# A change to a kernel

A Trainium2 kernel in raw Bass. Each change is traced through the code before it is run; then its result is given, and at the end why.

## The inputs

The reference program's inputs, by name, type and shape:

~~~text
dense_ctx: float32 [2048, 16]
ids: int32 [2048, 32]
tbl_0: float32 [12500, 16]
tbl_1: float32 [1000, 16]
tbl_2: float32 [1250, 16]
tbl_3: float32 [1000, 16]
tbl_4: float32 [1000, 16]
tbl_5: float32 [12500, 16]
tbl_6: float32 [1250, 16]
tbl_7: float32 [125000, 16]
tbl_8: float32 [125000, 16]
tbl_9: float32 [12500, 16]
tbl_10: float32 [12500, 16]
tbl_11: float32 [1000, 16]
tbl_12: float32 [1250, 16]
tbl_13: float32 [125000, 16]
tbl_14: float32 [1250, 16]
tbl_15: float32 [125000, 16]
tbl_16: float32 [1250, 16]
tbl_17: float32 [125000, 16]
tbl_18: float32 [1000, 16]
tbl_19: float32 [1250, 16]
tbl_20: float32 [1250, 16]
tbl_21: float32 [1250, 16]
tbl_22: float32 [1250, 16]
tbl_23: float32 [1000, 16]
tbl_24: float32 [1000, 16]
tbl_25: float32 [1250, 16]
tbl_26: float32 [12500, 16]
tbl_27: float32 [125000, 16]
tbl_28: float32 [12500, 16]
tbl_29: float32 [125000, 16]
tbl_30: float32 [125000, 16]
tbl_31: float32 [125000, 16]
W_top1: float32 [512, 512]
b_top1: float32 [512]
W_top2: float32 [512, 256]
b_top2: float32 [256]
W_top3: float32 [256, 1]
~~~

## The kernel

This version passes the check below. Lines that stand in the diff are not repeated here, as marked.

~~~python
from contextlib import ExitStack
import concourse.bass as bass
from concourse import mybir
P = 128
B, F, D = 2048, 32, 16
N_DENSE, H1, H2 = 16, 512, 256
N_PAIRS = F * (F - 1) // 2
TILES = B // P
HALF_TILES = TILES // 2
WRAP = F // 2
# ... lines 11 to 19 stand in the diff
I32 = mybir.dt.int32
ALU = mybir.AluOpType
ACT = mybir.ActivationFunctionType
# ... lines 23 to 38 stand in the diff
    for k in range(1, F // 2 + 1):
        for i in range(F if k < F // 2 else F // 2):
            a, b = sorted((FIELDS[i], FIELDS[(i + k) % F]))
            rows.append(a * (2 * F - a - 1) // 2 + b - a - 1)
    return rows + list(range(N_PAIRS, N_PAIRS + N_DENSE))
def dlrm_tower(nc, dense, ids, small_ids, ids_dram, w1_rows, tables, w1, b1, w2, b2, w3, out):
    with ExitStack() as ctx:
        def sb(name, shape, dt=F32):
            return ctx.enter_context(nc.sbuf_tensor(name, shape, dt))
        def sem(name):
# ... lines 49 to 59 stand in the diff
        last_onehot = sb("last_onehot", [ROWS, 2, 2, B], BF16)
        looked_up = sb("looked_up", [P, B], BF16)
        add_parts = sb("add_parts", [P, 2 * D], BF16)
        prod = sb("prod", [P, CHUNKS, P * D])
        ids_int = prod[:, 0:2, :].bitcast(I32)
# ... lines 65 to 73 stand in the diff
        w3_sb = sb("w3_sb", [P, H2 // P])
        b1_sb = sb("b1_sb", [P, H1 // P])
        b2_sb = sb("b2_sb", [P, H2 // P])
        rows_sb = sb("rows_sb", [P, CHUNKS], I32)
        ident = sb("ident", [P, P])
        bank = ctx.enter_context(nc.psum_tensor("bank", [P, 8, 512], F32))
        Z_BANK, H1_BANK, H2_BANK, Y_BANK = 0, 2, 4, 6
        LOOK_BANK, SMALL_BANK = 2, 6
        ids_loaded = sem("ids_loaded")
        rows_loaded = sem("rows_loaded")
        w1_loaded = sem("w1_loaded")
        w_loaded = sem("w_loaded")
        dense_loaded = [sem(f"dense_loaded{i}") for i in range(2)]
        ident_zeroed = sem("ident_zeroed")
        ident_ready = sem("ident_ready")
        row_of_made = sem("row_of_made")
        rows_ready = sem("rows_ready")
        add_parts_steps = sem("add_parts_steps")
        tab_cleared = sem("tab_cleared")
        parts_cleared = sem("parts_cleared")
        tab_loaded = [sem(f"tab_loaded{i}") for i in range(2)]
        ids_rows_loaded = sem("ids_rows_loaded")
        ids_rows_converted = sem("ids_rows_converted")
        ids_stored = sem("ids_stored")
        first_ids_loaded = [sem(f"first_ids_loaded{i}") for i in range(2)]
        first_ids = sem("first_ids")
        pair_ids_loaded = [sem(f"pair_ids_loaded{i}") for i in range(2)]
        first_part = sem("first_part")
        second_part = sem("second_part")
        rests = sem("rests")
        onehot_made = sem("onehot_made")
        onehot_used = sem("onehot_used")
        squared = sem("squared")
        last_made = sem("last_made")
        looked = sem("looked")
        look_copied = sem("look_copied")
        parts_added = sem("parts_added")
        small_copied = sem("small_copied")
        gathered = [sem(f"gathered{i}") for i in range(HALF_TILES)]
        prod_ready = sem("prod_ready")
        turned = sem("turned")
        last_prod = sem("last_prod")
        z_last_ready = sem("z_last_ready")
        z_copied = sem("z_copied")
        h1_ready = sem("h1_ready")
        h1_done = sem("h1_done")
        h2_ready = sem("h2_ready")
        h2_done = sem("h2_done")
        y_ready = sem("y_ready")
# ... lines 123 to 137 stand in the diff
            for i in range(2):
                load_table(i, tab_loaded[0])
            for i in range(2):
# ... lines 141 to 153 stand in the diff
            for t in range(2):
                sp.dma_start(z_last[:, t, LAST:P], dense_v[:, t, :]).then_inc(dense_loaded[t], 16)
            sp.dma_start(w2_sb[:], w2.rearrange("(c p) n -> p c n", p=P)).then_inc(w_loaded, 16)
# ... lines 157 to 176 stand in the diff
        def _(pool):
            nc.gpsimd.memset(ident[:], 0.0).then_inc(ident_zeroed, 1)
            pool.wait_ge(ident_zeroed, 1)
# ... lines 180 to 186 stand in the diff
                v = add_parts[:].rearrange("p (t d) -> p t d", t=2)
                nc.gpsimd.affine_select(out=v, in_=v, compare_op=ALU.not_equal, fill=1.0, base=-k * D,
                                        pattern=[[-HALF, 2], [-1, D]], channel_multiplier=1
                                        ).then_inc(add_parts_steps, 1)
            pool.wait_ge(ids_loaded, 16)
            def gather(t):
                s = t % HALF_TILES
                if t >= HALF_TILES:
                    pool.wait_ge(gathered[s], 16 * len(LARGE))
                for pos, f in enumerate(LARGE, WRAP):
                    nc.gpsimd.indirect_dma_start(
                        emb[:, t, pos * D:(pos + 1) * D], None, tables[f],
                        bass.IndirectOffsetOnAxis(ap=idx[:, t, f:f + 1], axis=0)).then_inc(gathered[s], 16)
            for t in range(TILES):
                gather(t)
                if t == 0:
                    pool.wait_ge(rows_loaded, 16)
                    for c in range(CHUNKS):
                        nc.gpsimd.indirect_dma_start(
                            w1_sb[:, c, :], None, w1,
                            bass.IndirectOffsetOnAxis(ap=rows_sb[:, c:c + 1], axis=0)).then_inc(w1_loaded, 16)
        @block.vector
        def _(dve):
            nc.vector.memset(y[:, 1:2], 0.0).then_inc(turned, CHUNKS - 1)
# ... lines 211 to 223 stand in the diff
                nc.vector.tensor_tensor(t, t, parts[:, slot, :, :, 0:D], ALU.subtract).then_inc(rests, 1)
            def third_part(q, slot):
# ... lines 226 to 256 stand in the diff
                e = emb[:, bass.ds(t, 1), 0:F * D].to_broadcast([P, ks, F * D])
                w = emb[:, bass.ds(t, 1), k0 * D:(k0 + F) * D].to_broadcast([P, ks, F * D])
                shifted = bass.AP(tensor=w.tensor, offset=w.offset, ap=[w.ap[0], [D, ks], w.ap[2]])
                return nc.vector.tensor_tensor(
                    prod[:, c, 0:ks * F * D].rearrange("p (k x) -> p k x", k=ks), e, shifted, ALU.mult)
            with dve.Fori(0, 2) as half:
                dve.wait_ge(small_copied, 2 * PAIRS - 1 + half)
                for s in range(HALF_TILES):
                    t = half * HALF_TILES + s
                    dve.wait_ge(gathered[s], (half + 1) * 16 * len(LARGE))
                    products(t, CHUNKS - 1)
                    half_way = (CHUNK - 1) * F * D
                    nc.vector.tensor_tensor(prod[:, CHUNKS - 1, half_way:LAST * D],
                                            emb[:, bass.ds(t, 1), 0:F * D // 2].rearrange("p a x -> p (a x)"),
                                            emb[:, bass.ds(t, 1), F * D // 2:F * D].rearrange("p a x -> p (a x)"),
                                            ALU.mult).then_inc(last_prod, 1)
                    dve.wait_ge(turned, 3 * t + 1)
                    products(t, 0).then_inc(prod_ready, 1)
                    dve.wait_ge(last_prod, t + 1)
                    nc.vector.tensor_reduce(z_last[:, s % 2, 0:LAST],
                                            prod[:, CHUNKS - 1, 0:LAST * D].rearrange("p (a d) -> p a d", d=D),
                                            AX.X, ALU.add).then_inc(z_last_ready, 1)
                    dve.wait_ge(turned, 3 * t + 2)
                    products(t, 1).then_inc(prod_ready, 1)
                    dve.wait_ge(turned, 3 * t + 3)
                    products(t, 2).then_inc(prod_ready, 1)
                    dve.wait_ge(z_last_ready, t + 1)
        @block.tensor
        def _(pe):
            def sum_chunk(t, s, c):
                pe.wait_ge(prod_ready, 3 * t + c + 1)
                v = prod[:, c, :].rearrange("p (a d) -> p d a", d=D)
                for d in range(D):
                    mm = nc.tensor.matmul(bank[:, Z_BANK + s % 2, c * P:(c + 1) * P], v[:, d, :], ident[:],
                                          start=(d == 0), stop=(d == D - 1), is_transpose=True)
                mm.then_inc(turned, 1)
            def turn_last(t, s):
                pe.wait_ge(z_last_ready, t + 1)
                pe.wait_ge(dense_loaded[s % 2], (t - s % 2) * 8 + 16)
# ... lines 296 to 361 stand in the diff
                    for t in range(HALF_TILES):
                        mm = nc.tensor.matmul(bank[:, SMALL_BANK + h, t * 2 * D:(t + 1) * 2 * D],
                                              looked_up[:, bass.ts(h * HALF_TILES + t, P)], add_parts[:],
                                              start=True, stop=True)
# ... lines 366 to 443 stand in the diff
                    for k in (0, F * D):
                        c = nc.scalar.copy(
# ... lines 446 to 451 stand in the diff
            act.wait_ge(rests, 1)
# ... lines 453 to 482 stand in the diff
    from concourse.bass_utils import run_bass_kernel_spmd
    nc = bacc.Bacc("TRN2", target_bir_lowering=False, num_devices=1)
    arrays = {}
    def given(name, a):
        a = np.ascontiguousarray(a)
        arrays[name] = a
        return nc.dram_tensor(name, a.shape, mybir.dt.from_np(a.dtype), kind="ExternalInput").ap()
    rows = np.array(mlp_input_rows(), np.int32).reshape(CHUNKS, P).T
    tables = [given(f"tbl_{f}", inputs[f"tbl_{f}"]) for f in range(F)]
    assert [inputs[f"tbl_{f}"].shape[0] for f in range(F)] == VOCABS
    small_ids = np.asarray(inputs["ids"]).T[SMALL]
    args = dict(small_ids=given("small_ids", small_ids), dense=given("dense", inputs["dense_ctx"]), ids=given("ids", inputs["ids"]),
                w1_rows=given("w1_rows", rows), tables=tables)
    for short, name in (("w1", "W_top1"), ("w2", "W_top2")):
        args[short] = given(short, inputs[name])
    for short, name in (("b1", "b_top1"), ("b2", "b_top2"), ("w3", "W_top3")):
        args[short] = given(short, np.asarray(inputs[name]).reshape(-1, P).T)
    args["ids_dram"] = nc.dram_tensor("ids_half_dram", (PAIRS, 2 * B), F16, kind="Internal").ap()
    out = nc.dram_tensor("y_out", (B, 1), F32, kind="ExternalOutput").ap()
    dlrm_tower(nc, out=out, **args)
    r = run_bass_kernel_spmd(nc, [arrays], core_ids=[0])
    return r.results[0]["y_out"]
~~~

## The check

Each version is built for the chip and then run in the instruction-level simulator with its race detector on. The run must end, and the outputs must be finite and agree with the reference within bounds. A version can fail by a data race, a semaphore race, a deadlock, NaN or inf, wrong values, a read of memory that it has not written, or a refusal by the build. The simulator fills memory that was never written with NaN and refuses most reads of bytes that still belong to an earlier tile. The race detector takes semaphore waits and drains, with what follows from them, as order. Queue order serves between TensorE's matmuls and transposes, except in the row-tile case below; on another engine it does not order a compute instruction's write after an earlier compute instruction's read, whatever the distance. It also counts as data races, when nothing orders them, two engines on one PSUM bank and 32-partition quadrant, reads included; two matmuls from different row tiles of one tiling mode into one bank and quadrant; and two Pool instructions in which different Q7 cores both read or both write the same 16 partitions, the cores being counted from each operand's start partition. A wait on an engine's compute instruction covers its earlier compute instructions. Most reads of SBUF or PSUM bytes last written under another tensor's name are refused, padding included.

## Change 1, to the kernel above

~~~diff
--- before.py
+++ after.py
@@ -11,9 +11,6 @@
 CHUNK = P // F
 CHUNKS = (N_PAIRS + N_DENSE) // P
 LAST = N_PAIRS - (CHUNKS - 1) * P
-GROUP = 2
-GROUPS = TILES // GROUP
-GB = GROUP * P
 F32 = mybir.dt.float32
 BF16 = mybir.dt.bfloat16
 F16 = mybir.dt.float16
@@ -23,16 +20,17 @@
 AX = mybir.AxisListType
 VOCABS = [12500, 1000, 1250, 1000, 1000, 12500, 1250, 125000, 125000, 12500, 12500, 1000, 1250, 125000, 1250, 125000,
           1250, 125000, 1000, 1250, 1250, 1250, 1250, 1000, 1000, 1250, 12500, 125000, 12500, 125000, 125000, 125000]
-SMALL = sorted(sorted(range(F), key=lambda f: VOCABS[f])[:WRAP], key=lambda f: -VOCABS[f])
+SMALL = [f for f in range(F) if VOCABS[f] == 1250] + [f for f in range(F) if VOCABS[f] == 1000][:6]
 LARGE = [f for f in range(F) if f not in SMALL]
 FIELDS = SMALL + LARGE
-SLICES = 10
-ROWS = max(VOCABS[f] for f in SMALL) // SLICES
-SHORT = sum(VOCABS[f] < ROWS * SLICES for f in SMALL)
+ROWS = 125
 PAIRS = len(SMALL) // 2
 PARTS = 3
 HALF = 64
-OWN = SLICES - 1
+SLICES = [VOCABS[SMALL[2 * q]] // ROWS for q in range(PAIRS)]
+OWN = [n - 1 for n in SLICES]
+MOST = max(SLICES)
+LONG = SLICES.count(MOST)
 RING = 3
 def mlp_input_rows():
     rows = []
@@ -49,11 +47,11 @@
             return ctx.enter_context(nc.semaphore(name))
         emb = sb("emb", [P, TILES, (F + WRAP) * D])
         idx = sb("idx", [P, TILES, F], I32)
-        tab = sb("tab", [ROWS, 2 * PAIRS, SLICES, D])
-        parts = sb("parts", [ROWS, 2, 2, SLICES, HALF], BF16)
-        row_of = sb("row_of", [ROWS, SLICES])
-        row_of_int = sb("row_of_int", [ROWS, SLICES], I32)
-        minus_row = sb("minus_row", [ROWS, 1])
+        tab = sb("tab", [ROWS, 2 * PAIRS, MOST, D])
+        parts = sb("parts", [ROWS, 2, 2, MOST, HALF], BF16)
+        row_of_int = sb("row_of_int", [ROWS, 2, MOST], I32)
+        row_of = sb("row_of", [ROWS, 2, MOST])
+        minus_row = sb("minus_row", [ROWS, 2])
         one = sb("one", [ROWS, 1])
         ids_half = sb("ids_half", [P, 2, 2, B], F16)
         onehot = sb("onehot", [ROWS, RING, 2, B], BF16)
@@ -65,9 +63,9 @@
         ids_rows = prod[0:2 * PAIRS, 2, :].bitcast(I32)
         ids_rows_half = prod[0:2 * PAIRS, 3, 0:B // 2].bitcast(F16)
         z_last = sb("z_last", [P, 2, P])
-        zT = sb("zT", [P, 2, CHUNKS, GB])
-        h1T = sb("h1T", [P, H1 // P, GB])
-        h2T = sb("h2T", [P, H2 // P, GB])
+        zT = sb("zT", [P, 2, CHUNKS, P])
+        h1T = sb("h1T", [P, H1 // P, P])
+        h2T = sb("h2T", [P, H2 // P, P])
         y = sb("y", [1, B])
         w1_sb = sb("w1_sb", [P, CHUNKS, H1])
         w2_sb = sb("w2_sb", [P, H1 // P, H2])
@@ -123,15 +121,19 @@
         y_copied = sem("y_copied")
         stored = sem("stored")
         dense_v = dense.rearrange("(t p) m -> p t m", p=P)
+        def own_before(q):
+            return OWN[0] * q if not isinstance(q, int) else sum(OWN[:q])
         def tile_turned(t):
             return (CHUNKS - 1) * (t + 2)
+        def ring_place(q, c):
+            return (c + (sum(OWN[LONG:q]) if isinstance(q, int) and q > LONG else 0)) % RING
         block = ctx.enter_context(nc.Block())
         @block.sync
         def _(sp):
             def load_table(i, loaded):
-                rows = VOCABS[SMALL[i]] // SLICES
-                sp.dma_start(tab[0:rows, i, :, :].rearrange("p c d -> p (c d)"),
-                             tables[SMALL[i]].rearrange("(p c) d -> p (c d)", c=SLICES)).then_inc(loaded, 16)
+                n = SLICES[i // 2]
+                sp.dma_start(tab[:, i, 0:n, :].rearrange("p c d -> p (c d)"),
+                             tables[SMALL[i]].rearrange("(p c) d -> p (c d)", c=n)).then_inc(loaded, 16)
             def load_pair_ids(q, slot):
                 sp.dma_start(ids_half[:, slot, :, :].rearrange("p i b -> p (i b)"),
                              ids_dram[bass.ds(q, 1), :].to_broadcast([P, 2 * B])).then_inc(pair_ids_loaded[slot], 16)
@@ -141,13 +143,10 @@
                 sp.dma_start(ids_int[:, i, :], small_ids[i:i + 1, :].to_broadcast([P, B])
                              ).then_inc(first_ids_loaded[i], 16)
             sp.dma_start(ids_rows, small_ids).then_inc(ids_rows_loaded, 16)
-            for i in range(2, 2 * PAIRS - SHORT):
+            for i in range(2, 2 * PAIRS):
                 load_table(i, tab_loaded[1])
             sp.wait_ge(ids_rows_converted, 1)
             sp.dma_start(ids_dram.rearrange("q (i b) -> (q i) b", i=2), ids_rows_half).then_inc(ids_stored, 16)
-            sp.wait_ge(tab_cleared, 1)
-            for i in range(2 * PAIRS - SHORT, 2 * PAIRS):
-                load_table(i, tab_loaded[1])
             sp.wait_ge(ids_stored, 16)
             load_pair_ids(1, 1)
             sp.dma_start(rows_sb[:], w1_rows).then_inc(rows_loaded, 16)
@@ -157,20 +156,23 @@
             sp.dma_start(w3_sb[:], w3).then_inc(w_loaded, 16)
             sp.dma_start(b1_sb[:], b1).then_inc(w_loaded, 16)
             sp.dma_start(b2_sb[:], b2).then_inc(w_loaded, 16)
-            with sp.Fori(1, PAIRS // 2) as j:
+            def next_pair_ids(q, slot):
+                sp.wait_ge(onehot_made, 2 * own_before(q - 1))
+                sp.nop(nofuse=True)
+                sp.wait_ge(last_made, 2 * (q - 1))
+                sp.nop(nofuse=True)
+                load_pair_ids(q, slot)
+            with sp.Fori(1, LONG // 2 + 1) as j:
                 for slot in range(2):
-                    q = 2 * j + slot
-                    sp.wait_ge(onehot_made, 2 * OWN * (q - 1))
-                    sp.nop(nofuse=True)
-                    sp.wait_ge(last_made, 2 * (q - 1))
-                    sp.nop(nofuse=True)
-                    load_pair_ids(q, slot)
+                    next_pair_ids(2 * j + slot, slot)
+            for q in range(LONG + 1, PAIRS):
+                next_pair_ids(q, q % 2)
             with sp.Fori(1, TILES // 2) as j:
                 for s in range(2):
                     sp.wait_ge(turned, tile_turned(2 * j + s - 2))
                     sp.dma_start(z_last[:, s, LAST:P], dense_v[:, bass.ds(2 * j + s, 1), :]
                                  ).then_inc(dense_loaded[s], 16)
-            sp.wait_ge(y_copied, GROUPS)
+            sp.wait_ge(y_copied, TILES)
             sp.dma_start(out.rearrange("b o -> o b"), y[:]).then_inc(stored, 16)
             sp.wait_ge(stored, 16)
         @block.gpsimd
@@ -180,7 +182,9 @@
             nc.gpsimd.affine_select(out=ident[:], in_=ident[:], compare_op=ALU.not_equal, fill=1.0, base=0,
                                     pattern=[[-1, P]], channel_multiplier=1).then_inc(ident_ready, 1)
             nc.gpsimd.memset(one[:], 1.0)
-            nc.gpsimd.iota(row_of_int[:], pattern=[[1, SLICES]], base=0, channel_multiplier=SLICES).then_inc(row_of_made, 1)
+            for k, n in enumerate((SLICES[0], SLICES[-1])):
+                nc.gpsimd.iota(row_of_int[:, k, :], pattern=[[1, MOST]], base=0, channel_multiplier=n
+                               ).then_inc(row_of_made, 1)
             nc.gpsimd.memset(add_parts[:], 0.0).then_inc(add_parts_steps, 1)
             for k in range(PARTS):
                 pool.wait_ge(add_parts_steps, k + 1)
@@ -211,13 +215,13 @@
             nc.vector.memset(y[:, 2:3], 0.0).then_inc(z_copied, 2)
             nc.vector.memset(y[:, 3:4], 0.0).then_inc(h1_done, 2)
             nc.vector.memset(y[:, 4:5], 0.0).then_inc(onehot_used, RING)
-            short = 2 * PAIRS - SHORT
-            nc.vector.memset(tab[P - 32:ROWS, short:, :, :], 0.0).then_inc(tab_cleared, 1)
+            nc.vector.memset(tab[:, 2 * LONG:, SLICES[-1]:, :], 0.0).then_inc(tab_cleared, 1)
             nc.vector.memset(parts[:, :, :, :, PARTS * D:], 0.0).then_inc(parts_cleared, 1)
-            dve.wait_ge(row_of_made, 1)
+            dve.wait_ge(row_of_made, 2)
             nc.vector.tensor_copy(row_of[:], row_of_int[:]).then_inc(rows_ready, 1)
-            nc.vector.tensor_scalar(minus_row[:], row_of_int[:, OWN:SLICES], -1.0, None, ALU.mult
-                                    ).then_inc(rows_ready, 1)
+            for k, n in enumerate((SLICES[0], SLICES[-1])):
+                nc.vector.tensor_scalar(minus_row[:, k:k + 1], row_of_int[:, k, n - 1:n], -1.0, None, ALU.mult
+                                        ).then_inc(rows_ready, 1)
             def rest_after_first(q, slot):
                 dve.wait_ge(first_part, q + 1)
                 t = tab[:, bass.ds(2 * q, 2), :, :]
@@ -226,31 +230,39 @@
                 dve.wait_ge(second_part, q + 1)
                 nc.vector.tensor_tensor(parts[:, slot, :, :, 2 * D:3 * D], tab[:, bass.ds(2 * q, 2), :, :],
                                         parts[:, slot, :, :, D:2 * D], ALU.subtract).then_inc(rests, 1)
-            def onehots(q, slot, prefetch):
-                for c in range(OWN):
-                    dve.wait_ge(onehot_used, OWN * q + c + 1)
+            def onehot_of(q, slot, c, i, n):
+                long = 0 if n == MOST else 1
+                nc.vector.tensor_scalar(onehot[:, ring_place(q, c), i, :], ids_half[0:ROWS, slot, i, :],
+                                        row_of[:, long, c:c + 1], None, ALU.is_equal).then_inc(onehot_made, 1)
+            def onehots(q, slot, n, start=0):
+                more = not isinstance(q, int) or q < PAIRS - 1
+                for c in range(start, n - 1):
+                    dve.wait_ge(onehot_used, own_before(q) + c + 1)
                     for i in range(2):
-                        nc.vector.tensor_scalar(onehot[:, c % RING, i, :], ids_half[0:ROWS, slot, i, :],
-                                                row_of[:, c:c + 1], None, ALU.is_equal).then_inc(onehot_made, 1)
-                    if prefetch and c == OWN // 2:
+                        onehot_of(q, slot, c, i, n)
+                    if more and c == n // 2 - 1:
                         rest_after_first(q + 1, 1 - slot)
-                    if prefetch and c == OWN - 1:
+                    if more and c == n - 2:
                         third_part(q + 1, 1 - slot)
             rest_after_first(0, 0)
             for i in range(2):
                 dve.wait_ge(first_ids_loaded[i], 16)
                 nc.vector.tensor_copy(ids_half[:, 0, i, :], ids_int[:, i, :]).then_inc(first_ids, 1)
-            third_part(0, 0)
-            dve.wait_ge(rows_ready, 2)
-            dve.wait_ge(first_ids, 2)
-            onehots(0, 0, True)
-            with dve.Fori(0, PAIRS // 2 - 1) as j:
+                if i == 0:
+                    third_part(0, 0)
+                    dve.wait_ge(rows_ready, 3)
+                dve.wait_ge(first_ids, i + 1)
+                for c in range(RING):
+                    onehot_of(0, 0, c, i, SLICES[0])
+            onehots(0, 0, SLICES[0], start=RING)
+            with dve.Fori(0, (LONG - 1) // 2) as j:
                 dve.wait_ge(pair_ids_loaded[1], 16 * j + 16)
-                onehots(2 * j + 1, 1, True)
+                onehots(2 * j + 1, 1, MOST)
                 dve.wait_ge(pair_ids_loaded[0], 16 * j + 16)
-                onehots(2 * j + 2, 0, True)
-            dve.wait_ge(pair_ids_loaded[1], 16 * (PAIRS // 2))
-            onehots(PAIRS - 1, 1, False)
+                onehots(2 * j + 2, 0, MOST)
+            for q in range(LONG, PAIRS):
+                dve.wait_ge(pair_ids_loaded[q % 2], 16 * ((q + 1) // 2))
+                onehots(q, q % 2, SLICES[q])
             def products(t, c):
                 k0 = 1 + c * CHUNK
                 ks = CHUNK if c < CHUNKS - 1 else CHUNK - 1
@@ -296,66 +308,68 @@
                 c = CHUNKS - 1
                 nc.tensor.matmul(bank[:, Z_BANK + s % 2, c * P:(c + 1) * P], z_last[:, s % 2, :], ident[:],
                                  start=True, stop=True, is_transpose=True)
-            def layer1(g, half, n):
-                pe.wait_ge(h1_done, 4 * g + n + 1)
+            def layer1(t, place, n):
+                pe.wait_ge(h1_done, 4 * t + n + 1)
                 for c in range(CHUNKS):
-                    mm = nc.tensor.matmul(bank[:, H1_BANK + n % 2, 0:GB], w1_sb[:, c, n * P:(n + 1) * P],
-                                          zT[:, half, c, :], start=(c == 0), stop=(c == CHUNKS - 1))
+                    mm = nc.tensor.matmul(bank[:, H1_BANK + n % 2, 0:P], w1_sb[:, c, n * P:(n + 1) * P],
+                                          zT[:, place, c, :], start=(c == 0), stop=(c == CHUNKS - 1))
                 mm.then_inc(h1_ready, 1)
-            def layer2(g, m):
+            def layer2(t, m):
                 if m == 0:
-                    pe.wait_ge(h1_done, 4 * g + 4 + 2)
+                    pe.wait_ge(h1_done, 4 * t + 4 + 2)
                 for c in range(H1 // P):
-                    mm = nc.tensor.matmul(bank[:, H2_BANK + m, 0:GB], w2_sb[:, c, m * P:(m + 1) * P],
+                    mm = nc.tensor.matmul(bank[:, H2_BANK + m, 0:P], w2_sb[:, c, m * P:(m + 1) * P],
                                           h1T[:, c, :], start=(c == 0), stop=(c == H1 // P - 1))
                 mm.then_inc(h2_ready, 1)
-            def layer3(g):
-                pe.wait_ge(h2_done, 2 * g + 2)
+            def layer3(t):
+                pe.wait_ge(h2_done, 2 * t + 2)
                 for c in range(H2 // P):
-                    mm = nc.tensor.matmul(bank[0:1, Y_BANK, 0:GB], w3_sb[:, c:c + 1],
+                    mm = nc.tensor.matmul(bank[0:1, Y_BANK, 0:P], w3_sb[:, c:c + 1],
                                           h2T[:, c, :], start=(c == 0), stop=(c == H2 // P - 1))
                 mm.then_inc(y_ready, 1)
-            def group(g, half, mlp):
-                prev = 1 - half
-                t = 2 * g
+            def tile(t, place):
+                mlp = not isinstance(t, int) or t > 0
                 pe.wait_ge(z_copied, t + 1)
-                sum_chunk(t, 0, 0)
+                sum_chunk(t, place, 0)
                 if mlp:
                     pe.wait_ge(z_copied, t + 2)
-                    layer1(g - 1, prev, 0)
-                turn_last(t, 0)
-                sum_chunk(t, 0, 1)
+                    layer1(t - 1, 1 - place, 0)
+                    layer1(t - 1, 1 - place, 1)
+                turn_last(t, place)
                 if mlp:
-                    layer1(g - 1, prev, 1)
-                sum_chunk(t, 0, 2)
+                    layer1(t - 1, 1 - place, 2)
+                    layer1(t - 1, 1 - place, 3)
+                sum_chunk(t, place, 1)
                 if mlp:
-                    layer1(g - 1, prev, 2)
-                pe.wait_ge(z_copied, t + 2)
-                sum_chunk(t + 1, 1, 0)
+                    layer2(t - 1, 0)
+                    layer2(t - 1, 1)
+                sum_chunk(t, place, 2)
                 if mlp:
-                    layer1(g - 1, prev, 3)
-                turn_last(t + 1, 1)
-                sum_chunk(t + 1, 1, 1)
-                if mlp:
-                    layer2(g - 1, 0)
-                    layer2(g - 1, 1)
-                sum_chunk(t + 1, 1, 2)
-                if mlp:
-                    layer3(g - 1)
-            def look_up(q, slot):
+                    layer3(t - 1)
+            def look_up(q, slot, n):
                 pe.wait_ge(rests, 2 * q + 2)
-                for c in range(SLICES):
-                    if c < OWN:
-                        pe.wait_ge(onehot_made, 2 * (OWN * q + c) + 2)
+                for c in range(n):
+                    if c == n - 1:
+                        pe.wait_ge(last_made, 2 * q + 2)
+                    elif isinstance(q, int) and q == 0 and c < RING:
+                        pe.wait_ge(onehot_made, RING + c + 1)
                     else:
-                        pe.wait_ge(last_made, 2 * q + 2)
-                    for g in range(4):
-                        for i in range(2):
-                            hot = onehot[:, c % RING, i, :] if c < OWN else last_onehot[:, slot, i, :]
-                            mm = nc.tensor.matmul(bank[i * HALF:(i + 1) * HALF, LOOK_BANK + g, :],
-                                                  parts[:, slot, i, c, :], hot[:, g * 512:(g + 1) * 512],
-                                                  start=(c == 0), stop=(c == SLICES - 1))
-                    mm.then_inc(onehot_used if c < OWN else looked, 1)
+                        pe.wait_ge(onehot_made, 2 * (own_before(q) + c) + 2)
+                    for h in range(2):
+                        if c == 0 and (not isinstance(q, int) or q > 0):
+                            pe.wait_ge(look_copied, 2 * q - 1 + h)
+                        for g in (2 * h, 2 * h + 1):
+                            for i in range(2):
+                                hot = onehot[:, ring_place(q, c), i, :] if c < n - 1 else last_onehot[:, slot, i, :]
+                                mm = nc.tensor.matmul(bank[i * HALF:(i + 1) * HALF, LOOK_BANK + g, :],
+                                                      parts[:, slot, i, c, :], hot[:, g * 512:(g + 1) * 512],
+                                                      start=(c == 0), stop=(c == n - 1))
+                        if c == n - 1:
+                            mm.then_inc(looked, 1)
+                        elif h == 1:
+                            mm.then_inc(onehot_used, 1)
+                    if c == 1 and (not isinstance(q, int) or q > 0):
+                        whole(q - 1)
             def whole(q):
                 for h in range(2):
                     pe.wait_ge(look_copied, 2 * q + 1 + h)
@@ -366,78 +380,66 @@
                     mm.then_inc(parts_added, 1)
             pe.wait_ge(parts_cleared, 1)
             pe.wait_ge(add_parts_steps, 1 + PARTS)
-            with pe.Fori(0, PAIRS // 2) as j:
-                for slot in range(2):
-                    look_up(2 * j + slot, slot)
-                    whole(2 * j + slot)
+            look_up(0, 0, SLICES[0])
+            with pe.Fori(0, (LONG - 1) // 2) as j:
+                look_up(2 * j + 1, 1, MOST)
+                look_up(2 * j + 2, 0, MOST)
+            for q in range(LONG, PAIRS):
+                look_up(q, q % 2, SLICES[q])
+            whole(PAIRS - 1)
             pe.wait_ge(ident_ready, 1)
-            group(0, 0, False)
+            tile(0, 0)
             pe.wait_ge(w1_loaded, 16 * CHUNKS)
             pe.wait_ge(w_loaded, 64)
-            with pe.Fori(0, GROUPS // 2 - 1) as j:
-                group(2 * j + 1, 1, True)
-                group(2 * j + 2, 0, True)
-            group(GROUPS - 1, 1, True)
+            with pe.Fori(0, TILES // 2 - 1) as j:
+                tile(2 * j + 1, 1)
+                tile(2 * j + 2, 0)
+            tile(TILES - 1, 1)
             pe.wait_ge(z_copied, TILES + 2)
-            for n in range(4):
-                layer1(GROUPS - 1, 1, n)
-            for m in range(2):
-                layer2(GROUPS - 1, m)
-            layer3(GROUPS - 1)
+            for n in range(H1 // P):
+                layer1(TILES - 1, 1, n)
+            for m in range(H2 // P):
+                layer2(TILES - 1, m)
+            layer3(TILES - 1)
         @block.scalar
         def _(act):
-            def copy_z(t, half, s):
+            def copy_z(t, place):
                 act.wait_ge(turned, tile_turned(t))
-                nc.scalar.copy(zT[:, half, :, s * P:(s + 1) * P],
-                               bank[:, Z_BANK + s, :].rearrange("p (c b) -> p c b", c=CHUNKS)
+                nc.scalar.copy(zT[:, place, :, :],
+                               bank[:, Z_BANK + place, :].rearrange("p (c b) -> p c b", c=CHUNKS)
                                ).then_inc(z_copied, 1)
-            def relu1(g, n):
-                act.wait_ge(h1_ready, 4 * g + n + 1)
-                nc.scalar.activation(h1T[:, n, :], bank[:, H1_BANK + n % 2, 0:GB], ACT.Relu,
+            def relu1(t, n):
+                act.wait_ge(h1_ready, 4 * t + n + 1)
+                nc.scalar.activation(h1T[:, n, :], bank[:, H1_BANK + n % 2, 0:P], ACT.Relu,
                                      bias=b1_sb[:, n:n + 1]).then_inc(h1_done, 1)
-            def relu2(g, m):
-                act.wait_ge(h2_ready, 2 * g + m + 1)
-                nc.scalar.activation(h2T[:, m, :], bank[:, H2_BANK + m, 0:GB], ACT.Relu,
+            def relu2(t, m):
+                act.wait_ge(h2_ready, 2 * t + m + 1)
+                nc.scalar.activation(h2T[:, m, :], bank[:, H2_BANK + m, 0:P], ACT.Relu,
                                      bias=b2_sb[:, m:m + 1]).then_inc(h2_done, 1)
-            def copy_y(g):
-                act.wait_ge(y_ready, g + 1)
-                nc.scalar.copy(y[0:1, bass.ts(g, GB)], bank[0:1, Y_BANK, 0:GB]).then_inc(y_copied, 1)
-            def group(g, half):
-                relu1(g - 1, 0)
-                relu1(g - 1, 1)
-                copy_z(2 * g, half, 0)
-                relu1(g - 1, 2)
-                relu1(g - 1, 3)
-                relu2(g - 1, 0)
-                relu2(g - 1, 1)
-                copy_z(2 * g + 1, half, 1)
-                copy_y(g - 1)
+            def copy_y(t):
+                act.wait_ge(y_ready, t + 1)
+                act.nop(nofuse=True)
+                nc.scalar.copy(y[0:1, bass.ts(t, P)], bank[0:1, Y_BANK, 0:P]).then_inc(y_copied, 1)
+            def tile(t, place):
+                for n in range(H1 // P):
+                    relu1(t - 1, n)
+                for m in range(H2 // P):
+                    relu2(t - 1, m)
+                copy_z(t, place)
+                copy_y(t - 1)
             def first(q, slot):
                 nc.scalar.copy(parts[:, slot, :, :, 0:D], tab[:, bass.ds(2 * q, 2), :, :]).then_inc(first_part, 1)
             def second(q, slot):
                 nc.scalar.copy(parts[:, slot, :, :, D:2 * D], tab[:, bass.ds(2 * q, 2), :, :]
                                ).then_inc(second_part, 1)
-            def square(q, slot, i):
+            def square(q, slot, i, long):
                 nc.scalar.activation(last_onehot[:, slot, i, :], ids_half[0:ROWS, slot, i, :], ACT.Square,
-                                     bias=minus_row[:]).then_inc(squared, 1)
+                                     bias=minus_row[:, long:long + 1]).then_inc(squared, 1)
             def last_hot(q, slot, i):
                 act.wait_ge(squared, 2 * q + i + 1)
                 nc.scalar.activation(last_onehot[:, slot, i, :], last_onehot[:, slot, i, :], ACT.Relu,
                                      bias=one[:], scale=-1.0).then_inc(last_made, 1)
-            def pair(q, slot, ids_count):
-                if ids_count is not None:
-                    first(q + 1, 1 - slot)
-                    act.wait_ge(pair_ids_loaded[1 - slot], ids_count)
-                    square(q + 1, 1 - slot, 0)
-                    square(q + 1, 1 - slot, 1)
-                    last_hot(q + 1, 1 - slot, 0)
-                    act.wait_ge(rests, 2 * q + 3)
-                    last_hot(q + 1, 1 - slot, 1)
-                    second(q + 1, 1 - slot)
-                act.wait_ge(looked, q + 1)
-                for h in range(2):
-                    nc.scalar.copy(looked_up[:, h * B // 2:(h + 1) * B // 2].rearrange("p (g b) -> p g b", g=2),
-                                   bank[:, LOOK_BANK + 2 * h:LOOK_BANK + 2 * h + 2, :]).then_inc(look_copied, 1)
+            def small_to_emb(q):
                 for h in range(2):
                     act.wait_ge(parts_added, 2 * q + h + 1)
                     act.nop(nofuse=True)
@@ -446,6 +448,24 @@
                             emb[:, h * HALF_TILES:(h + 1) * HALF_TILES, bass.ds(2 * D * q + k, 2 * D)],
                             bank[:, SMALL_BANK + h, 0:HALF_TILES * 2 * D].rearrange("p (t x) -> p t x", t=HALF_TILES))
                     c.then_inc(small_copied, 1)
+            def ahead(q, slot, ids_count, long):
+                first(q, slot)
+                act.wait_ge(pair_ids_loaded[slot], ids_count)
+                square(q, slot, 0, long)
+                square(q, slot, 1, long)
+                last_hot(q, slot, 0)
+                act.wait_ge(rests, 2 * q + 1)
+                last_hot(q, slot, 1)
+                second(q, slot)
+            def copy_looked(q):
+                for h in range(2):
+                    act.wait_ge(looked, 2 * q + h + 1)
+                    nc.scalar.copy(looked_up[:, h * B // 2:(h + 1) * B // 2].rearrange("p (g b) -> p g b", g=2),
+                                   bank[:, LOOK_BANK + 2 * h:LOOK_BANK + 2 * h + 2, :]).then_inc(look_copied, 1)
+            def pair(q, slot, ids_count, long):
+                ahead(q + 1, 1 - slot, ids_count, long)
+                small_to_emb(q - 1)
+                copy_looked(q)
             act.dma_start(idx[:], ids.rearrange("(t p) f -> p t f", p=P)).then_inc(ids_loaded, 16)
             act.wait_ge(tab_loaded[0], 32)
             first(0, 0)
@@ -453,30 +473,39 @@
             second(0, 0)
             act.wait_ge(ids_rows_loaded, 16)
             nc.scalar.copy(ids_rows_half, ids_rows).then_inc(ids_rows_converted, 1)
-            act.wait_ge(rows_ready, 2)
-            act.wait_ge(first_ids, 2)
-            square(0, 0, 0)
-            square(0, 0, 1)
+            act.wait_ge(rows_ready, 3)
+            for i in range(2):
+                act.wait_ge(first_ids, i + 1)
+                square(0, 0, i, 0)
+            act.wait_ge(tab_loaded[1], 16 * (2 * PAIRS - 2))
+            act.wait_ge(tab_cleared, 1)
+            first(1, 1)
             last_hot(0, 0, 0)
+            act.wait_ge(rests, 3)
             last_hot(0, 0, 1)
-            act.wait_ge(tab_loaded[1], 16 * (2 * PAIRS - 2))
-            pair(0, 0, 16)
-            with act.Fori(0, PAIRS // 2 - 1) as j:
-                pair(2 * j + 1, 1, 16 * j + 16)
-                pair(2 * j + 2, 0, 16 * j + 32)
-            pair(PAIRS - 1, 1, None)
+            second(1, 1)
+            act.wait_ge(pair_ids_loaded[1], 16)
+            square(1, 1, 0, 0)
+            square(1, 1, 1, 0)
+            last_hot(1, 1, 0)
+            last_hot(1, 1, 1)
+            copy_looked(0)
+            for q in range(1, PAIRS - 1):
+                pair(q, q % 2, 16 * ((q + 2) // 2), 0 if q + 1 < LONG else 1)
+            small_to_emb(PAIRS - 2)
+            copy_looked(PAIRS - 1)
+            small_to_emb(PAIRS - 1)
             act.wait_ge(w_loaded, 64)
-            copy_z(0, 0, 0)
-            copy_z(1, 0, 1)
-            with act.Fori(0, GROUPS // 2 - 1) as j:
-                group(2 * j + 1, 1)
-                group(2 * j + 2, 0)
-            group(GROUPS - 1, 1)
-            for n in range(4):
-                relu1(GROUPS - 1, n)
-            for m in range(2):
-                relu2(GROUPS - 1, m)
-            copy_y(GROUPS - 1)
+            copy_z(0, 0)
+            with act.Fori(0, TILES // 2 - 1) as j:
+                tile(2 * j + 1, 1)
+                tile(2 * j + 2, 0)
+            tile(TILES - 1, 1)
+            for n in range(H1 // P):
+                relu1(TILES - 1, n)
+            for m in range(H2 // P):
+                relu2(TILES - 1, m)
+            copy_y(TILES - 1)
 def kernel(**inputs):
     import numpy as np
     import concourse.bacc as bacc
~~~

### Trace

1. Hunks in order.
- Constants: GROUP, GROUPS and GB go. SMALL becomes ten 1250-row fields plus six of the 1000-row fields. SLICES and OWN are per-pair lists.
- Buffers: `tab`, `parts`, `row_of`, `row_of_int`, `minus_row`, `zT`, `h1T`, `h2T` change shape.
- Helpers: `own_before` and `ring_place` are new.
- SP: table loads, id prefetch, y wait.
- Pool: two iotas.
- Vector: the `tab` memset, rows, one-hot order and loops.
- PE: `tile`, `look_up` split in halves, `whole(q-1)` inside `look_up`.
- ACT: `tile`, `ahead`, `copy_looked`, `small_to_emb`, startup order.

2. Constants. VOCABS has 1250 at 2, 6, 12, 14, 16, 19, 20, 21, 22, 25: ten fields. It has 1000 at seven places, of which six are taken. SMALL has 16 entries, LARGE 16, PAIRS 8. SLICES = [10]*5+[8]*3, OWN = [9]*5+[7]*3, MOST 10, LONG 5. 125*10 and 125*8 match the tables. FIELDS is SMALL + LARGE and feeds `mlp_input_rows`, and the emb positions follow SMALL and then LARGE, so the order is consistent.

3. Ring. Are places continuous across the length change? Uses before q=5 are 45, and 45%3=0; `ring_place(5,c)`=c%3. Before q=6: 52%3=1, and the code adds 7%3=1. Before q=7: 59%3=2, and 14%3=2. Inside loops q is at most 4, where 9q is a multiple of 3. All agree.

4. `tab`. The removed SP wait on `tab_cleared` guarded a clear that overlapped the loads. The memset is now `tab[:, 10:, 8:, :]`, while loads i=10..15 write `tab[:, i, 0:8, :]`: disjoint bytes. First readers of slices 8 and 9 are ACT's `first(5,..)`, after `act.wait_ge(tab_cleared, 1)`. Vector's rest follows through `first_part`. Loads i=2..15 give 14*16=224, matching `16 * (2 * PAIRS - 2)`.

5. Row numbers. iota gives n*p+c for n=10 and n=8. `row_of_made` reaches 2 and Vector waits 2. `rows_ready` is 1+2=3, and both Vector and ACT wait 3. `minus_row` column k takes slice n-1. `square` uses flag 0 for q+1<5, else 1, as does `onehot_of` by n. The Pool iotas write separate bytes from the same start partition. Ids below 1250 are exact in fp16.

6. SP id prefetch. Fori(1,3) gives q=2..5, then q=6 and 7. For q=2 it waits `onehot_made` 18 and `last_made` 2: both readers of pair 0. For q=5 it waits 72 and 8. For q=6, 90; for q=7, 2*52=104. These are exactly the ends of pair q-2. Slot 1 counts 16, 32, 48, 64 for q=1, 3, 5, 7; slot 0 counts 16, 32, 48 for q=2, 4, 6. Vector waits 16j+16 in two trips, then 48, 48, 64. ACT waits `16*((q+2)//2)`: 16, 32, 32, 48, 48, 64 for pairs 2..7. They match.

7. Vector pair 0. The first three one-hots of i=0 raise `onehot_made` to 3, those of i=1 to 6. PE waits `RING + c + 1` = 4, 5, 6, so both halves of slice c exist. Slice 3 waits 8 and Vector makes 7 and 8. Is skipping `onehot_used` for c<3 a hazard? The ring is fresh then. At c=3 Vector waits 4 = the initial 3 plus PE's use of slice 0. At q=7, c=6 it waits 59+7=66, which is 63 uses: indices 0..62, and index 65 reuses the place of 62. That closes it.

8. Rests. Vector takes the rest at c=4 (c=3 for n=8) and the third part at c=8 (c=6). The last pair has `more` false. ACT's `wait_ge(rests, 3)` follows `first(1,1)`; Vector reaches c=4 needing only PE on slices 0 and 1, and PE needs `rests` 2, already given. ACT's `second(0,0)` precedes everything that waits for it. No cycle.

9. `parts` and `last_onehot` reuse. `ahead(q+1)` in `pair(q)` overwrites the slot of q-1. The preceding `copy_looked(q-1)` waited `looked` 2q, the end of look_up(q-1). For q=1 this is `copy_looked(0)`, printed before the loop.

10. Lookup banks. look_up accumulates in banks 2..5. On the last slice, h=0 finishes banks 2 and 3 and raises `looked`; PE then writes 4 and 5 while ACT reads 2 and 3. The next pair's c=0 waits `look_copied` 2q-1+h: for q=1, 1 before banks 2,3 and 2 before 4,5. All K are 125 or 128, so there is one row tile. The two 64-column halves occupy separate quadrants, so `start` clears only its own bits, as the Trainium skill's PSUM page describes. Middle matmuls of `whole` go to banks 6 and 7.

11. Is `looked_up` overwritten under `whole(q-1)`? `small_to_emb(q-1)` waits `parts_added` 2q before `copy_looked(q)`. Is bank 6 rewritten under ACT's reads? `whole(q)` waits `look_copied` from a copy issued after those reads, and a wait on an engine's compute instruction covers its earlier compute instructions. Deadlock: whole(q-1) inside look_up(q) needs only `copy_looked(q-1)`, issued before `pair(q)`. PE's slices then need `last_made` 2q+2 from `ahead(q)`, earlier still. Vector's third part of q+1 needs `second` in `ahead(q+1)`, ahead of `copy_looked(q)`. Last: `whole(7)` waits 15 and 16. No cycle.

12. PE tower. `z_copied` starts at 2; sum_chunk(t) waits t+1, hence copy t-2, same bank. layer1(t-1) waits t+2, hence copy t-1. `tile_turned(t)`=3t+6 holds after sum 2 of tile t, and `turn_last` precedes it. layer1(t',n) waits 4t'+n+1 with initial 2, so the previous relu on that bank parity is done. layer2 waits 4t'+6, all four relus. Final wait 18 = 2+16.

13. Reuse in the tower. relu1(t,0) overwrites h1T after layer1(t,0) completed, which follows layer2(t-1); the skill's TensorE page says matmuls complete in program order. relu2 likewise follows layer3(t-1). Y bank 6: layer3(t) waits `h2_done` 2t+2, and relu2(t) comes after copy_y(t-1) on ACT. zT[place] is rewritten by copy_z(t) after layer1(t-2). Dense waits for t=2 give 32, for t=15 give 128: eight loads per slot. `y_copied` reaches 16.

14. ACT and PE loops: copy_z(t) needs sum 2, which needs only products and layers already served; copy_y(t-1) then needs layer3(t-1). PE's next tile needs copy_z(t). No cycle.

15. Build. One-bank outputs are 128 or 512 fp32; buffers shrink overall. At c=0 in the loop three PE waits stand in a row; the passing code already had two, and how the builder packs them is not shown.

16. Weighing: the riskiest new access is the next pair's c=0 lookup into banks 2..5 with copies still pending, closed by `pe.wait_ge(look_copied, 2 * q - 1 + h)`. No fault was found; the forecast is a pass, with residual risk in builder handling of waits.

Verdict before the run: it passes the check (chance of passing: 88 in 100).

### Result

The version passed the check.

## Why change 1 passed

A near version read memory that it had not written, or went out of bounds:

~~~text
RuntimeError: Attempt to read data for sbuf tensor tab (id: 8) accessed memory that's partially uninitialized
~~~

From that version to this one:

~~~diff
--- before.py
+++ after.py
@@ -88,4 +88,5 @@
         rows_ready = sem("rows_ready")
         add_parts_steps = sem("add_parts_steps")
+        tab_cleared = sem("tab_cleared")
         parts_cleared = sem("parts_cleared")
         tab_loaded = [sem(f"tab_loaded{i}") for i in range(2)]
@@ -215,4 +216,5 @@
             nc.vector.memset(y[:, 3:4], 0.0).then_inc(h1_done, 2)
             nc.vector.memset(y[:, 4:5], 0.0).then_inc(onehot_used, RING)
+            nc.vector.memset(tab[:, 2 * LONG:, SLICES[-1]:, :], 0.0).then_inc(tab_cleared, 1)
             nc.vector.memset(parts[:, :, :, :, PARTS * D:], 0.0).then_inc(parts_cleared, 1)
             dve.wait_ge(row_of_made, 2)
@@ -477,4 +479,5 @@
                 square(0, 0, i, 0)
             act.wait_ge(tab_loaded[1], 16 * (2 * PAIRS - 2))
+            act.wait_ge(tab_cleared, 1)
             first(1, 1)
             last_hot(0, 0, 0)
@@ -488,8 +491,5 @@
             last_hot(1, 1, 1)
             copy_looked(0)
-            with act.Fori(0, LONG // 2 - 1) as j:
-                pair(2 * j + 1, 1, 16 * j + 16, 0)
-                pair(2 * j + 2, 0, 16 * j + 32, 0)
-            for q in range(LONG - 2 + LONG % 2, PAIRS - 1):
+            for q in range(1, PAIRS - 1):
                 pair(q, q % 2, 16 * ((q + 2) // 2), 0 if q + 1 < LONG else 1)
             small_to_emb(PAIRS - 2)
~~~

The weak place is the short tables. `load_table` fills `tab[:, i, 0:n, :]`, and for pairs 5 to 7 n is 8, while `first`, `second` and the Vector subtractions take `tab[:, bass.ds(2 * q, 2), :, :]`, all ten slices. Before their first read, slices 8 and 9 of fields 10 to 15 therefore have one writer only: `nc.vector.memset(tab[:, 2 * LONG:, SLICES[-1]:, :], 0.0)`. ACT waits for it with `act.wait_ge(tab_cleared, 1)` before `first(1, 1)`, so before the first reader of those slices, `first(5, 1)`. Vector's own reads follow through `first_part`. The clear and the loads touch separate slices, so SP no longer needs its wait.

The near version lacks the semaphore, the memset and the wait. Its ACT loop differs too: `act.Fori(0, LONG // 2 - 1)` runs once, for pairs 1 and 2, and the following `range` starts at 4, so `pair(3, ...)` is skipped. That is a separate fault, which the message does not report and the repair also removes. Its message names `tab` as partially uninitialized, which fits this hole. The reader is likely `first(5, 1)`, since the message names no instruction. The deciding rule is the check's: no read of memory that was never written.

`look_up` with n = 8 uses only slices 0 to 7 of `parts`, so the stale values would not enter a sum. Harm on a chip from this read alone is not shown by the code (not run).

The other main risk, new lookups in banks 2 to 5 while copies are pending, is closed by `pe.wait_ge(look_copied, 2 * q - 1 + h)`.

The trace in hindsight. Step 4 decided it: it found the disjoint clear, the first readers of slices 8 and 9, and the wait before them. Step 16 ranked the lookup banks as riskiest. That risk is real and closed, but the near run exposed the slices of step 4.

Step 1 is false in listing `tab` and `parts` among the buffers that change shape: the old ROWS and SLICES were 125 and 10, as ROWS and MOST are now, so both keep their shapes. Step 15 is false in "One-bank outputs are 128 or 512 fp32": each matmul in `whole` writes `2 * D` = 32 columns, still within a bank. Recounted and correct: 66 for the last ring wait, 104 for the last id prefetch, 224 for `tab_loaded`, 18 for the last `z_copied` wait.

The pass settles step 15's doubt about three PE waits in a row for the build and simulator only. Step 15 left the packing of those waits open; no other step rested on unseen lines.

To carry over. When tables of different lengths share one padded buffer and whole-buffer reads remain, check that the slices beyond the short loads have a writer, and that every first reader waits for it.
